# A change to a kernel

A Trainium2 kernel in raw Bass. Each change is traced through the code before it is run; then its result is given, and at the end why.

## The inputs

The reference program's inputs, by name, type and shape:

~~~text
x: float32 [100000, 128]
src: int32 [25000]
dst: int32 [25000]
edge_attr_4: float32 [25000, 4]
edge_attr_8: float32 [25000, 8]
edge_type_8: int32 [25000]
edge_weight: float32 [25000]
node_vec1: float32 [100000, 1]
node_vec1_n2: float32 [100000, 1]
L0_gnn_weight: float32 [128, 128]
L0_gnn_bias: float32 [128]
L1_gnn_W1: float32 [128, 128]
L1_gnn_b1: float32 [128]
L1_gnn_Wg: float32 [128, 128]
L1_gnn_att_src: float32 [1, 4, 32]
L1_gnn_att_dst: float32 [1, 4, 32]
L1_gnn_bias_g: float32 [128]
L1_gnn_W2: float32 [128, 128]
L1_gnn_b2: float32 [128]
L2_gnn_hyperedge_weight: float32 [20000]
L2_gnn_W: float32 [128, 128]
L2_gnn_b: float32 [128]
L3_gnn_w1_s: float32 [32, 32]
L3_gnn_w1_v: float32 [32, 32]
L3_gnn_Wfc1: float32 [8, 64]
L3_gnn_Wfc2: float32 [64, 128]
L3_gnn_w2_s: float32 [2, 32, 32]
L3_gnn_w2_v: float32 [2, 32, 32]
~~~

## The kernel

This version passes the check below. Parts that the changes do not touch are left out, as marked.

~~~python
import math
from contextlib import ExitStack
import concourse.bass as bass
from concourse import mybir
N, E, D = 100000, 25000, 128
M = 20000
H, C = 4, 32
MUL, NSC, HID = 32, 8, 64
P = 128
TILES = math.ceil(E / P)
EP = TILES * P
F = 256
LANES = EP // F
GROUP = 4
NG = TILES // GROUP
GE = GROUP * P
UNROLL = 4
ROW = 132
COL_A, COL_B, COL_HW, COL_DV = 128, 129, 130, 131
SPARE = UNROLL * GROUP * P
TABLE = N + 1 + SPARE
REC = 16
# ... lines 23 to 28 stand in the diff
PER_LANE = N // P
CHUNK = 11
NCHUNK = PER_LANE // CHUNK
LEFT = N - PER_LANE * P
DBUF = 3
SIGN = -2147483648
fp32 = mybir.dt.float32
i32 = mybir.dt.int32
class Group:
    def __init__(self, step, place):
        self.step, self.place = step, place
        self.g = step * UNROLL + place
        self.slot = place % 2
    def use(self, slots=2):
        return self.step * (UNROLL // slots) + self.place // slots
    def before(self, n=1):
# ... lines 45 to 78 left out
    def link(self, ins):
        self.need(self.done(ins))
# ... lines 81 to 98 left out
def build_gnn(nc, x, src, dst, edge_attr_4, edge_attr_8, edge_weight, node_vec1, node_vec1_n2,
# ... lines 100 to 103 left out
    AX = mybir.AxisListType
    rec_raw = nc.dram_tensor("rec_raw", (EP, REC), fp32).ap()
    rec_d = nc.dram_tensor("rec_d", (EP, REC), fp32).ap()
    keys_dram = {k: nc.dram_tensor(f"keys_{k}", (EP + 2,), fp32).ap() for k in ("dst", "clip", "src")}
    he_dram = nc.dram_tensor("he", (EP, D), fp32).ap()
    w_dram = nc.dram_tensor("edge_w", (P, TILES * 2 * D), fp32).ap()
    ctx = ExitStack()
    with ctx:
# ... lines 112 to 115 left out
        bank = [ctx.enter_context(nc.psum_tensor(f"bank{k}", [P, 512], fp32)) for k in range(8)]
        big = sb("big", [P, TILES * ROW])
        work = sb("work", [P, 14000])
        rec = sb("rec", [P, TILES * REC])
        rec_s = sb("rec_s", [P, TILES * 4])
        sc_s = sb("sc_s", [P, TILES * 4])
        sc_d = sb("sc_d", [P, TILES * 4])
        al = sb("al", [P, TILES * H])
        key_col = {k: sb(f"key_{k}", [P, TILES]) for k in ("dst", "clip", "src")}
        cnt_col = sb("cnt_col", [P, TILES])
        steps_down = sb("steps_down", [1, 1], i32)
        wt_col = sb("wt_col", [P, TILES])
        hsc_col = sb("hsc_col", [P, TILES])
        dvis_s = sb("dvis_s", [P, TILES])
        idx = {k: sb(f"idx_{k}", [P, TILES], i32)
               for k in ("e_d", "e_s", "src_d", "dst_d", "add_d", "dst_s", "last_s", "add_s")}
        ident = sb("ident", [P, P])
        pos = sb("pos", [P, F], i32)
# ... lines 134 to 152 left out
        rec_st = big[:, 0:4096]
        src_i, dst_i = big[:, 4096:4352].bitcast(i32), big[:, 4352:4608].bitcast(i32)
        wt_in, at4_in, at8_in = big[:, 4608:4864], big[:, 4864:5888], big[:, 5888:7936]
# ... lines 156 to 158 left out
        key_f, tmp_f = lane_bufs[6], lane_bufs[7]
        tmp_g = big[:, 10240:10496]
        next_i = tmp_g.bitcast(i32)
# ... lines 162 to 168 left out
        zeros = big[:, LB + ROW:LB + ROW + SPARE // P * ROW]
        assert LB + (SPARE // P + 1) * ROW <= TILES * ROW
        hw_last = wv_st[:, 95:96]
        worst = wv_st[:, 94:95]
        SC = 2400
        wk = [work[0:LANES, SC + k * F:SC + (k + 1) * F] for k in range(15)]
        keyl, prevl, nextl, sprev, snext, eqp, eqn, isl = wk[0:8]
        fa, fb, posf, trash = wk[8:12]
        clipl, clprev, clnext = wk[12:15]
        SC += 15 * F
        ends, endz, carry = (work[0:LANES, SC + 4 * k:SC + 4 * k + 4] for k in range(3))
        rows, run = work[0:4, SC + 16:SC + 272], work[0:4, SC + 272:SC + 372]
        SC += 384
        alb, fw, bw, tt4 = (work[0:LANES, SC + k * H * F:SC + (k + 1) * H * F] for k in range(4))
# ... lines 183 to 185 left out
        asked, answered = sem("pe_asked"), sem("pe_answered")
        pads_ready, raw_in, rec_ready, raw_stored = sem("pads_ready"), sem("raw_in"), sem("rec_ready"), sem("raw_stored")
# ... lines 188 to 192 left out
        keys_ready, keys_stored, keys_in = sem("keys_ready"), sem("keys_stored"), sem("keys_in")
        e_ready = sem("sorted_edges_ready")
        recs_ready, recs_stored = sem("recs_ready"), sem("recs_stored")
        exp_asked, exp_done = sem("exp_asked"), sem("exp_done")
        stage = sem("stage_done")
        flag_ready = sem("flag_ready")
# ... lines 199 to 204 left out
        def load_unsorted(eng):
            eng.wait_ge(flag_ready, 1)
# ... lines 207 to 295 left out
        def _(sp):
# ... lines 297 to 321 left out
            sp.dma_start(hw_last, hw[M - 1:M].partition_broadcast(P)).then_inc(dvec_in, 16)
# ... lines 323 to 325 left out
            sp.dma_start(nvh[full:full + 1, 0:rest], hw[full * PER_LANE:M].unsqueeze(0)).then_inc(dvec_in, 16)
# ... lines 327 to 337 left out
            sp.dma_start(left_rows[:, 0:D], x[P * PER_LANE:N, :]).then_inc(left_in, 16)
            sp.dma_start(left_rows[:, COL_A:COL_A + 1], node_vec1[P * PER_LANE:N, :]).then_inc(left_in, 16)
            sp.dma_start(left_rows[:, COL_B:COL_B + 1], node_vec1_n2[P * PER_LANE:N, :]).then_inc(left_in, 16)
            sp.wait_ge(left_sum, 1)
            sp.dma_start(table[P * PER_LANE:N, :], left_rows).then_inc(left_out, 16)
            sp.dma_start(table[N:N + 1, :], zeros[0:1, 0:ROW]).then_inc(left_out, 16)
            sp.dma_start(table[N + 1:TABLE, :].rearrange("(p r) c -> p (r c)", p=P), zeros[:, 0:SPARE // P * ROW]
# ... lines 345 to 374 left out
            def body(G):
                load_keys(sp, G, "clip", S2, "S2")
# ... lines 377 to 398 left out
        def _(pool):
# ... lines 400 to 404 left out
            g_.memset(ident[:, :], 0.0).then_inc(consts_ready, 1)
            g_.iota(pos[:, :], pattern=[[1, F]], base=0, channel_multiplier=F)
# ... lines 407 to 411 left out
            g_.affine_select(out=ident[:, :], in_=ident[:, :], compare_op=ALU.not_equal, fill=1.0, base=0,
                             pattern=[[-1, P]], channel_multiplier=1).then_inc(consts_ready, 1)
            taken = {"gather": 0, "add": 0}
# ... lines 415 to 445 left out
            def adds(name, of, ready=None, ring_=dl4_r):
                def move(G):
# ... lines 448 to 452 left out
                    for k in range(GROUP):
                        g_.indirect_dma_start(table[:, :], bass.IndirectOffsetOnAxis(ap=idxa_r[G.place][:, k:k + 1], axis=0),
                                              ring_[G.place][:, k * ROW:(k + 1) * ROW], None, compute_op=ALU.add
                                              ).then_inc(added.of(G), 16)
                return with_indices("add", of, name, move)
            pool.wait_ge(raw_stored, 16)
            unsorted = load_unsorted(pool)
            with pool.If(unsorted > 0):
                pool.wait_ge(e_ready, 1)
                for_groups(pool, gathers("P1", rec_raw, [idx["e_d"]], R["taken"], REC))
            with pool.If(unsorted < 1):
# ... lines 464 to 466 left out
            for_groups(pool, gathers("P2", rec_d, [idx["e_s"]], R["taken"], REC, done_before=NG))
            stage_end(pool, 1)
            for_groups(pool, gathers("S0", table, [idx["dst_s"]]))
            rows_in.wait_all(pool, "S0")
            for_groups(pool, adds("S0", [idx["add_s"]], ring_=rows_r))
            added.wait_all(pool, "S0")
            stage_end(pool, 2)
            for_groups(pool, gathers("S1", table, [idx["src_d"], idx["dst_d"]], S1["taken"], ring_=rows8_r))
            stage_end(pool, 3)
            stage_end(pool, 4)
            for_groups(pool, adds("S1b", [idx["add_d"]], S1b["kept"]))
            added.wait_all(pool, "S1b")
            stage_end(pool, 5)
            for_groups(pool, gathers("S2", table, [idx["src_d"]], S2["taken"]))
            stage_end(pool, 6)
            take = gathers("S3", he_dram, [idx["last_s"]], S3["sums"], D)
            add = adds("S3", [idx["add_s"]], S3["kept"], dl4h_r)
            def body(G):
                take(G)
                if G.from_(3):
                    add(G.before(3))
            for_groups(pool, body)
            for g in (NG - 3, NG - 2, NG - 1):
                add(group(g))
            added.wait_all(pool, "S3")
            stage_end(pool, 7)
            for_groups(pool, gathers("S4", table, [idx["src_d"]]))
            rows_in.wait_all(pool, "S4")
            for_groups(pool, adds("S4", [idx["add_d"]], ring_=rows_r))
# ... lines 496 to 498 left out
        def _(pe):
            T = nc.tensor
            count = [0]
            def asked_next():
                count[0] += 1
                pe.wait_ge(asked, count[0])
            def flip_blocks(of, cols_of, n_in, width):
                for b in range(2):
                    last = T.transpose(bank[0][0:width, b * n_in:(b + 1) * n_in], cols_of(of, b), ident[0:n_in, 0:n_in])
                last.then_inc(answered, 1)
            lane_blocks = lambda ap, b: ap[:, b * P:(b + 1) * P]
            col_blocks = lambda ap, b: ap[:, b::2]
            def carries(n, row):
                asked_next()
                T.transpose(bank[1][0:n, 0:LANES], ends[:, 0:n], ident[0:LANES, 0:LANES])
                T.transpose(bank[1][0:n, LANES:2 * LANES], endz[:, 0:n], ident[0:LANES, 0:LANES]).then_inc(answered, 1)
                asked_next()
# ... lines 516 to 521 stand in the diff
                T.transpose(bank[0][:, k * P:(k + 1) * P], wts[w][:, :], ident[:, :])
# ... lines 523 to 534 stand in the diff
                asked_next()
# ... lines 536 to 543 stand in the diff
                sort_transposes()
# ... lines 545 to 562 stand in the diff
            def sum_tiles(G, S, rhs, lhs, out, ready):
                pe.wait_ge(S["sel"], G.g + 1)
                if ready:
                    pe.wait_ge(S[ready], G.g + 1)
                if G.from_(2):
                    pe.wait_ge(S["chained"], G.g - 1)
                for t in range(GROUP):
                    last = T.matmul(out[:, t * P:(t + 1) * P], lhs[:, t * P:(t + 1) * P], rhs[:, t * P:(t + 1) * P],
                                    start=True, stop=True)
                return last
            def sums(G):
                pe.wait_ge(S0["selw"], G.g + 1)
                sum_tiles(G, S0, selw_r[G.slot], h_r[G.slot], bank[G.slot], "h")
                for t in range(GROUP):
                    last = T.matmul(bank[2 + G.slot][0:1, t * P:(t + 1) * P], small[G.slot][:, 64 + t:65 + t],
                                    sel_r[G.slot][:, t * P:(t + 1) * P], start=True, stop=True)
                last.then_inc(S0["sums"], 1)
            def delta(G):
# ... lines 581 to 583 left out
                for t in range(GROUP):
                    T.matmul(bank[4 + G.slot][:, t * P:(t + 1) * P], uT_r[G.slot][:, t * P:(t + 1) * P],
                             wts["W0"][:, :], start=True, stop=True)
                for t in range(GROUP):
                    last = T.matmul(bank[6 + G.slot][:, t:t + 1], row_r[G.slot][0:1, t * P:(t + 1) * P], one[0:1, 0:1],
# ... lines 589 to 597 left out
            def turn(G):
# ... lines 599 to 601 left out
                for t in range(W8):
                    last = T.transpose(bank[t // 4][:, t % 4 * P:(t % 4 + 1) * P], h8[G.slot][:, t * P:(t + 1) * P], ident[:, :])
                last.then_inc(S1["hT"], 1)
            def first(G):
# ... lines 606 to 608 left out
                for k in range(2):
                    last = T.matmul(bank[2 + k][:, :], wts["W1T"][:, :], hT8[:, k * 512:(k + 1) * 512], start=True, stop=True)
                last.then_inc(S1["xx"], 1)
            def second(G):
# ... lines 613 to 616 left out
                for t in range(GROUP):
                    T.matmul(bank[4][:, t * P:(t + 1) * P], xxT8[:, t * P:(t + 1) * P], wts["WgT"][:, :], start=True, stop=True)
                for t in range(GROUP):
                    o = bank[5][:, t * H:(t + 1) * H]
                    T.matmul(o, xxT8[:, t * P:(t + 1) * P], attw[:, 0:4], start=True, stop=False)
                    last = T.matmul(o, xxT8[:, 512 + t * P:512 + (t + 1) * P], attw[:, 4:8], start=False, stop=True)
# ... lines 623 to 631 left out
            asked_next()
            alc = al[:, :].rearrange("p (t h) -> p t h", h=H)
            for h in range(H):
                for b in range(2):
                    c0 = (h % 2) * F + b * P
                    last = T.transpose(bank[2 + h // 2][0:LANES, c0:c0 + P], alc[:, b::2, h], ident[:, :])
            last.then_inc(answered, 1)
            carries(H, fwd_row)
            carries(H, bwd_row)
            carries(H, fwd_row)
            carries(H, bwd_row)
            asked_next()
            for h in range(H):
                for b in range(2):
                    c0 = (h % 2) * TILES + b * LANES
                    last = T.transpose(bank[2 + h // 2][:, c0:c0 + LANES], tt4[:, h * F + b * P:h * F + (b + 1) * P],
                                       ident[0:LANES, 0:LANES])
            last.then_inc(answered, 1)
# ... lines 650 to 652 left out
            def delta(G):
# ... lines 654 to 656 left out
                for t in range(GROUP):
                    o = bank[4 + G.slot][:, t * P:(t + 1) * P]
                    T.matmul(o, one[0:1, :], negc1[0:1, :], start=True, stop=False)
                    last = T.matmul(o, z_r[G.slot][:, t * P:(t + 1) * P], wts["W2T"][:, :], start=False, stop=True)
# ... lines 661 to 671 left out
            def turn(G):
# ... lines 673 to 675 left out
                for t in range(GROUP):
                    last = T.transpose(bank[4 + G.slot][:, t * P:(t + 1) * P], uT_r[G.slot][:, t * P:(t + 1) * P], ident[:, :])
# ... lines 678 to 688 left out
            def delta(G):
# ... lines 690 to 692 left out
                for t in range(GROUP):
                    last = T.matmul(bank[2][:, t * P:(t + 1) * P], uT_r[G.slot][:, t * P:(t + 1) * P],
                                    wts["L2T"][:, :], start=True, stop=True)
                last.then_inc(S3["delta"], 1)
            def net_in(G):
                pe.wait_ge(S3["at"], G.g + 1)
                for t in range(GROUP):
                    last = T.transpose(bank[3][0:NSC, t * P:(t + 1) * P], small[G.slot][:, t * NSC:(t + 1) * NSC], ident[:, :])
                last.then_inc(S3["atT"], 1)
            def net_mid(G):
                pe.wait_ge(S3["atTs"], G.g + 1)
                T.matmul(bank[5][0:HID, :], fc1[:, :], row_r[0][0:NSC, :], start=True, stop=True).then_inc(S3["fc"], 1)
            def net_out(G):
# ... lines 706 to 708 left out
                for t in range(GROUP):
                    last = T.matmul(bank[6][:, t * P:(t + 1) * P], z_r[0][0:HID, t * P:(t + 1) * P], fc2[:, :],
# ... lines 711 to 722 left out
            def turn(G):
# ... lines 724 to 726 left out
                for t in range(GROUP):
                    last = T.transpose(bank[0][:, t * P:(t + 1) * P], h_r[G.slot][:, t * P:(t + 1) * P], ident[:, :])
                last.then_inc(S4["hT"], 1)
            def linear(G):
# ... lines 731 to 733 left out
                for t in range(GROUP):
                    last = T.matmul(bank[1 + G.slot][:, t * P:(t + 1) * P], hT_s[:, t * P:(t + 1) * P], wts["B1"][:, :],
# ... lines 736 to 770 left out
        def _(act):
# ... lines 772 to 774 left out
            for to, of, c in ((src_i, src, 1), (dst_i, dst, 1), (wt_in, edge_weight, 1)):
                act.dma_start(to[0:full, :], of[0:full * F].rearrange("(q f) -> q f", f=F)).then_inc(raw_in, 16)
                act.dma_start(to[full:full + 1, 0:rest], of[full * F:E].unsqueeze(0)).then_inc(raw_in, 16)
            full, rest = (E - 1) // F, (E - 1) % F
            act.dma_start(next_i[0:full, :], dst[1:full * F + 1].rearrange("(q f) -> q f", f=F)).then_inc(raw_in, 16)
            act.dma_start(next_i[full:full + 1, 0:rest], dst[full * F + 1:E].unsqueeze(0)).then_inc(raw_in, 16)
            full, rest = E // F, E % F
            for to, of, c in ((at4_in, edge_attr_4, 4), (at8_in, edge_attr_8, 8)):
                act.dma_start(to[0:full, :], of[0:full * F, :].rearrange("(q f) c -> q (f c)", f=F)).then_inc(raw_in, 16)
                act.dma_start(to[full:full + 1, 0:rest * c], of[full * F:E, :].rearrange("(q f) c -> q (f c)", q=1)
                              ).then_inc(raw_in, 16)
            act.wait_ge(rec_ready, 1)
            act.dma_start(rec_raw.rearrange("(q f) c -> q (f c)", f=F), rec_st[0:LANES, :]).then_inc(raw_stored, 16)
# ... lines 788 to 795 left out
            unsorted = load_unsorted(act)
# ... lines 797 to 803 left out
            def exchange_keys(which, n_keys, n_done):
                act.wait_ge(keys_ready, n_keys)
# ... lines 806 to 811 left out
            def neighbours(which, n):
                k = keys_dram[which]
                act.dma_start(prevl, k[0:EP].rearrange("(q f) -> q f", f=F)).then_inc(keys_in, 16)
                act.dma_start(nextl, k[2:EP + 2].rearrange("(q f) -> q f", f=F)).then_inc(keys_in, 16)
                act.wait_ge(keys_in, 32 * n)
# ... lines 817 to 819 left out
            act.wait_ge(recs_ready, 1)
# ... lines 821 to 847 left out
            def weigh(G):
                act.wait_ge(S0["sel"], G.g + 1)
                w4 = cols4(rec_s, G, 16)
                for t in range(GROUP):
                    c = slice(t * P, (t + 1) * P)
                    last = S_.mul(selw_r[G.slot][:, c], sel_r[G.slot][:, c], w4[:, 4 * t + R_W:4 * t + R_W + 1])
# ... lines 854 to 899 left out
            act.dma_start(keyl, keys_dram["dst"][1:EP + 1].rearrange("(q f) -> q f", f=F)).then_inc(keys_in, 16)
            neighbours_again = keys_dram["dst"]
            act.dma_start(prevl, neighbours_again[0:EP].rearrange("(q f) -> q f", f=F)).then_inc(keys_in, 16)
            act.dma_start(nextl, neighbours_again[2:EP + 2].rearrange("(q f) -> q f", f=F)).then_inc(keys_in, 16)
            act.wait_ge(keys_in, 32 * 2 + 48)
# ... lines 905 to 956 left out
            def attrs(G):
                if G.from_(2):
                    act.wait_ge(S3["atT"], G.g - 1)
                S_.copy(small[G.slot][:, 0:GROUP * NSC].rearrange("p (t c) -> p t c", c=NSC),
                       cols4(rec, G, GROUP * REC).rearrange("p (t c) -> p t c", c=REC)[:, :, R_A8:R_A8 + NSC]
# ... lines 962 to 1012 left out
        def _(dve):
            V = nc.vector
            order = Order(dve, vec)
            link, done, need = order.link, order.done, order.need
            count = [0]
            def ask(ins):
                count[0] += 1
                ins.then_inc(asked, 1)
                dve.wait_ge(answered, count[0])
            link(V.memset(src_i, N))
            link(V.memset(dst_i, N))
            link(V.memset(next_i, N))
            link(V.memset(wt_in, 0.0))
# ... lines 1026 to 1032 stand in the diff
            ask(V.tensor_copy(wts["lbgB"][:, :], lbg.broadcast_to([P, P])))
            link(V.tensor_copy(attw[:, :], bank[1][:, 0:8]))
            for k, w in enumerate(("W1T", "WgT", "L2T")):
                b = {"W1T": 0, "WgT": 1, "L2T": 3}[w]
                link(V.tensor_copy(wts[w][:, :], bank[0][:, b * P:(b + 1) * P]))
            ask(V.tensor_copy(wts["W2T"][:, :], bank[0][:, 2 * P:3 * P]))
            link(V.tensor_scalar(negc1[:, :], bank[1][0:1, 128:256], -1.0, None, ALU.mult))
            link(V.tensor_tensor(wts["K1"][:, :], wts["K1"][:, :], bank[1][:, 128:256], ALU.add))
            link(V.tensor_tensor(wts["K1"][:, :], wts["K1"][:, :], wts["K2"][:, :], ALU.add))
            link(V.tensor_tensor(wts["C"][:, :], wts["C"][:, :], wts["K1"][:, :], ALU.add))
            link(V.tensor_scalar(wts["B1"][:, :], wts["B1"][:, :], 1.0 / math.sqrt(MUL), None, ALU.mult))
            out_scale = 1.0 / math.sqrt(2.0 * MUL) / math.sqrt(16.0)
            for k, b in enumerate(("B2a", "B2b")):
                link(V.tensor_scalar(wts[b][0:32, 0:32], wts[b][0:32, 0:32],
                                     out_scale if k == 0 else out_scale / math.sqrt(3.0), None, ALU.mult))
                for a in range(3):
# ... lines 1049 to 1066 stand in the diff
            link(V.tensor_tensor(gray, gray, pos[:, :], ALU.bitwise_xor))
            def to_int(ap):
                return ap.bitcast(i32)
            def turn_signs(k):
                of, by = (pos[:, :], 30) if k == 0 else (gray, 31 - k)
                link(V.tensor_scalar(flip, of, by, SIGN, ALU.logical_shift_left, ALU.bitwise_and))
                link(V.tensor_tensor(to_int(sort_b[0]), to_int(sort_b[0]), flip, ALU.bitwise_xor))
            def step(bufs, b, dist, ask_pe=False):
                x_ = bufs[b].rearrange("p (n two d) -> p n two d", two=2, d=dist)
                y_ = bufs[1 - b].rearrange("p (n two d) -> p n two d", two=2, d=dist)
                done(V.tensor_tensor(y_[:, :, 0, :], x_[:, :, 0, :], x_[:, :, 1, :], ALU.min))
                ins = V.tensor_tensor(y_[:, :, 1, :], x_[:, :, 0, :], x_[:, :, 1, :], ALU.max)
                if ask_pe:
# ... lines 1080 to 1086 stand in the diff
                link(V.tensor_scalar(m_i, tmp_f, float(LEAST), None, ALU.add))
                link(V.scalar_tensor_tensor(to_int(sort_b[0]), m_i, LOG, pos[:, :], ALU.logical_shift_left, ALU.bitwise_or))
                link(V.tensor_scalar(m_i, kf, float(MID), None, ALU.is_lt))
                link(V.scalar_tensor_tensor(to_int(sort_b[0]), m_i, 31, to_int(sort_b[0]), ALU.logical_shift_left, ALU.bitwise_or))
                turn_signs(0)
                for k in range(1, LOG + 1):
                    b = 0
                    if k <= 8:
                        dists = [1 << j for j in range(k - 1, -1, -1)]
# ... lines 1096 to 1101 stand in the diff
                        for_ask = V.tensor_copy(sort_a[1][:, 0:1], sort_b[0][:, 0:1])
                        ask(for_ask)
                        link(V.tensor_copy(sort_a[0].rearrange("p (q b) -> p b q", b=2),
                                           bank[0][:, 0:F].rearrange("p (b q) -> p b q", b=2)))
                        a = 0
                        for j in range(k - 1, 7, -1):
                            step(sort_a, a, (1 << j) // P, ask_pe=(j == 8))
# ... lines 1109 to 1116 stand in the diff
                ask(V.tensor_copy(sort_a[1][:, 0:1], sort_b[0][:, 0:1]))
                link(V.tensor_copy(sort_a[0].rearrange("p (q b) -> p b q", b=2),
                                   bank[0][:, 0:F].rearrange("p (b q) -> p b q", b=2)))
            def unpack(edge_idx, n):
                link(V.tensor_scalar(to_int(tmp_g)[:, 0:TILES], to_int(sort_a[0])[:, 0:TILES], (1 << LOG) - 1, None,
                                     ALU.bitwise_and))
                V.tensor_scalar(edge_idx[:, :], to_int(tmp_g)[:, 0:TILES], float(EP - 1), None, ALU.min).then_inc(e_ready, 1)
                s_i = to_int(sort_b[0])[0:LANES, :]
                link(V.tensor_scalar(to_int(tmp_f)[0:LANES, :], s_i, LOG, 0xffff, ALU.logical_shift_right, ALU.bitwise_and))
                link(V.tensor_scalar(fa, to_int(tmp_f)[0:LANES, :], float(-LEAST), None, ALU.add))
                link(V.tensor_scalar(to_int(tmp_f)[0:LANES, :], s_i, 31, None, ALU.logical_shift_right))
                link(V.tensor_scalar(fb, to_int(tmp_f)[0:LANES, :], -2.0, 1.0, ALU.mult, ALU.add))
                link(V.tensor_tensor(fa, fa, fb, ALU.mult))
                V.tensor_scalar(keyl, fa, float(MID), None, ALU.add).then_inc(keys_ready, 1)
                dve.wait_ge(keys_ready, n)
            def to_cols(ins, out, dt_copy=True):
                ask(ins)
                link(V.tensor_copy(out.rearrange("p (q b) -> p b q", b=2),
                                   bank[0][:, 0:TILES].rearrange("p (b q) -> p b q", b=2)))
            def run_flags(k_, p_, n_):
                done(V.tensor_tensor(sprev, k_, p_, ALU.is_equal))
                done(V.tensor_tensor(snext, k_, n_, ALU.is_equal))
                done(V.tensor_scalar(eqp, k_, p_[:, 0:1], None, ALU.is_equal))
                done(V.tensor_scalar(eqn, k_, n_[:, F - 1:F], None, ALU.is_equal))
                link(V.tensor_tensor(isl, k_, n_, ALU.not_equal))
            def carries(n, first, ends_of, z_of, op1, op0, initial, forward):
                link(V.tensor_copy(ends[:, 0:n], ends_of))
                ask(V.tensor_copy(endz[:, 0:n], z_of.broadcast_to([LANES, n])))
                done(V.memset(run[0:n, :], initial))
                link(V.tensor_copy(rows[0:n, 0:2 * LANES], bank[1][0:n, 0:2 * LANES]))
                if forward:
                    ask(V.tensor_tensor_scan(run[0:n, 1:LANES + 1], rows[0:n, LANES:2 * LANES], rows[0:n, 0:LANES],
                                             initial, op0, op1))
                else:
                    ask(V.tensor_tensor_scan(run[0:n, LANES - 1::-1], rows[0:n, 2 * LANES - 1:LANES - 1:-1],
                                             rows[0:n, LANES - 1::-1], initial, op0, op1))
                link(V.tensor_copy(carry[:, 0:n], bank[1][0:LANES, 256:256 + n]))
# ... lines 1154 to 1157 left out
            def run_sums(v, out, n):
                for h in range(n):
                    last = V.tensor_tensor_scan(head(out, h), sprev, head(v, h), 0.0, ALU.mult, ALU.add)
                    done(last)
                need(order.off)
                carries(n, 0, ends_of(out, n, F - 1), eqp[:, F - 1:F], ALU.add, ALU.mult, 0.0, True)
                for h in range(n):
                    done(V.scalar_tensor_tensor(head(out, h), eqp, carry[:, h:h + 1], head(out, h), ALU.mult, ALU.add))
                need(order.off)
            def spread_last(v, out, n):
                for h in range(n):
                    done(V.tensor_tensor_scan(head(out, h)[:, ::-1], snext[:, ::-1], head(v, h)[:, ::-1], 0.0,
                                              ALU.mult, ALU.add))
                need(order.off)
                carries(n, 0, ends_of(out, n, 0), eqn[:, 0:1], ALU.add, ALU.mult, 0.0, False)
                for h in range(n):
                    done(V.scalar_tensor_tensor(head(out, h), eqn, carry[:, h:h + 1], head(out, h), ALU.mult, ALU.add))
                need(order.off)
            def targets(add_idx):
                link(V.tensor_tensor(fa, keyl, trash, ALU.subtract))
                link(V.tensor_tensor(fa, fa, isl, ALU.mult))
                to_cols(V.tensor_tensor(fa, fa, trash, ALU.add), add_idx[:, :])
# ... lines 1180 to 1183 left out
            chunks = [0]
            def dense_chunks(n):
                for k in range(chunks[0], min(chunks[0] + n, NCHUNK)):
                    d_ = dense[k % DBUF]
                    r = slice(k * CHUNK, (k + 1) * CHUNK)
                    dve.wait_ge(dense_in[k % DBUF], 16 * (k // DBUF + 1))
                    V.tensor_copy(d_[:, :, COL_A], nv1[:, r])
                    V.tensor_copy(d_[:, :, COL_B], nv2[:, r])
                    V.tensor_copy(d_[:, :, COL_HW], nvh[:, r])
                    V.tensor_tensor(d_[:, :, 0:D], d_[:, :, 0:D], over(wts["C"][:, :], CHUNK), ALU.add).then_inc(dense_sum, 1)
                chunks[0] = min(chunks[0] + n, NCHUNK)
            def dense_rest():
                dense_chunks(NCHUNK)
                dve.wait_ge(left_in, 48)
                done(V.tensor_copy(left_rows[:, COL_HW:COL_HW + 1], hw_last[0:LEFT, :]))
                done(V.memset(left_rows[:, COL_DV:COL_DV + 1], 0.0))
                done(V.tensor_copy(zeros[0:1, COL_HW:COL_HW + 1], hw_last[0:1, :]))
                V.tensor_tensor(left_rows[:, 0:D], left_rows[:, 0:D], wts["C"][0:LEFT, :], ALU.add).then_inc(left_sum, 1)
# ... lines 1202 to 1208 stand in the diff
                link_, order.off = order.off, start
                V.tensor_copy(keyl, key_f[0:LANES, :]).then_inc(keys_ready, 1)
                dve.wait_ge(keys_ready, 1)
                dve.sem_inc(e_ready, 1)
                dve.sem_inc(asked, count[0] - start_asked)
# ... lines 1214 to 1254 stand in the diff
                dense_rest()
            with dve.If(unsorted > 0):
                dve.sem_inc(vec, order.off - start)
            to_cols(V.tensor_copy(fb, keyl), key_col["src"][:, :])
            dve.wait_ge(keys_in, 64)
            run_flags(keyl, prevl, nextl)
            targets(idx["add_s"])
            dve.wait_ge(R["taken"], 2 * NG)
            rs = rec_s[:, :].rearrange("p (t c) -> p t c", c=4)
            link(V.tensor_copy(idx["dst_s"][:, :], rs[:, :, R_DST]))
            link(V.tensor_copy(idx["last_s"][:, :], rs[:, :, R_LAST]))
            stage_end(dve, 1)
# ... lines 1267 to 1277 left out
            def scales(G, S, tiles, weight=None):
# ... lines 1279 to 1281 left out
                if weight is not None:
                    link(V.tensor_tensor(s[:, 0:tiles], s[:, 0:tiles], weight, ALU.mult))
                V.scalar_tensor_tensor(s[:, 8:8 + tiles], s[:, 80:80 + 2 * tiles:2], -1.0, s[:, 0:tiles],
                                       ALU.mult, ALU.mult).then_inc(S["norm"], 1)
            def matrices(G, S, which, name):
# ... lines 1287 to 1289 left out
                done(V.tensor_tensor(t4(sel_r[G.slot]), here, wide(cols4(key_col[which], G)), ALU.is_equal))
                V.tensor_tensor(t4(ind_r[G.slot]), here, wide(k[:, 0:GE:P]), ALU.is_equal).then_inc(S["sel"], 1)
            def chain(G, S, banks, ring_, free, first=(), lag=2):
# ... lines 1293 to 1295 left out
                for t in range(GROUP):
                    for k, b in enumerate(banks):
# ... lines 1298 to 1304 left out
                        ins = V.scalar_tensor_tensor(ring_[G.slot][:, o + t * P:o + (t + 1) * P],
                                                     ind_r[G.slot][:, t * P:(t + 1) * P], before,
                                                     b[:, t * P:(t + 1) * P], ALU.mult, ALU.add)
# ... lines 1308 to 1325 left out
            def chains(G):
# ... lines 1327 to 1329 left out
                for t in range(GROUP):
# ... lines 1331 to 1337 left out
                    done(V.scalar_tensor_tensor(row_r[G.slot][0:1, c], ind_r[G.slot][0:1, c], d0,
                                                bank[2 + G.slot][0:1, c], ALU.mult, ALU.add))
                    ins = V.scalar_tensor_tensor(uT_r[G.slot][:, c], ind_r[G.slot][:, c], u0, bank[G.slot][:, c],
                                                 ALU.mult, ALU.add)
# ... lines 1342 to 1357 left out
            def logits(G):
# ... lines 1359 to 1361 left out
                V.scalar_tensor_tensor(cols4(al, G, 16), small[G.slot][:, 112:128], 0.2, small[G.slot][:, 112:128],
                                       ALU.mult, ALU.max).then_inc(S1["logits"], 1)
# ... lines 1364 to 1386 left out
            link(V.tensor_scalar(hsc_col[:, :], key_col["dst"][:, :], float(M), None, ALU.is_lt))
            link(V.tensor_tensor(wt_col[:, :], wt_col[:, :], hsc_col[:, :], ALU.mult))
            link(V.tensor_scalar(hsc_col[:, :], cnt_col[:, :], 1.0, None, ALU.max))
            link(V.reciprocal(hsc_col[:, :], hsc_col[:, :]))
            link(V.tensor_tensor(hsc_col[:, :], hsc_col[:, :], d4[:, :, 2], ALU.mult))
            link(V.tensor_tensor(rec3[:, :, R_A4:R_A4 + 4], rec3[:, :, R_A4:R_A4 + 4], wide(s4[:, :, 0], 4), ALU.mult))
            stage_end(dve, 3)
            dve.wait_ge(keys_in, 64 + 48)
            run_flags(keyl, prevl, nextl)
            ask(V.tensor_copy(fb, keyl))
            for k in range(2):
                done(V.tensor_copy(alb[:, 512 * k:512 * (k + 1)], bank[2 + k][0:LANES, :]))
            need(order.off)
            link(V.tensor_scalar(fa, sprev, 1.0, BIG_NUM, ALU.subtract, ALU.mult))
            link(V.tensor_scalar(fb, eqp, 1.0, BIG_NUM, ALU.subtract, ALU.mult))
            for h in range(H):
                done(V.tensor_tensor_scan(head(fw, h), fa, head(alb, h), -BIG_NUM, ALU.add, ALU.max))
            need(order.off)
            carries(H, 0, ends_of(fw, H, F - 1), fb[:, F - 1:F], ALU.max, ALU.add, -BIG_NUM, True)
            for h in range(H):
                done(V.scalar_tensor_tensor(head(fw, h), fb, carry[:, h:h + 1], head(fw, h), ALU.add, ALU.max))
            need(order.off)
            h4 = lambda ap: ap.rearrange("p (h f) -> p h f", h=H)
            link(V.tensor_tensor(h4(fw), h4(fw), over(isl, H), ALU.mult))
            spread_last(fw, bw, H)
            V.tensor_tensor(alb, alb, bw, ALU.subtract).then_inc(exp_asked, 1)
            dve.wait_ge(exp_done, 1)
            run_sums(alb, fw, H)
            link(V.tensor_tensor(h4(fw), h4(fw), over(isl, H), ALU.mult))
            spread_last(fw, bw, H)
            link(V.tensor_scalar(bw, bw, 1e-16, None, ALU.add))
            link(V.reciprocal(bw, bw))
            ask(V.tensor_tensor(tt4, alb, bw, ALU.mult))
            alc = al[:, :].rearrange("p (q b h) -> p h b q", b=2, h=H)
            for h in range(H):
                c0 = (h % 2) * TILES
                link(V.tensor_copy(alc[:, h], bank[2 + h // 2][:, c0:c0 + TILES].rearrange("p (b q) -> p b q", b=2)))
# ... lines 1424 to 1504 left out
            def features(G):
# ... lines 1506 to 1517 left out
                V.tensor_tensor(f[:, :, 0:4, :], e_[:, :, 0:32].unsqueeze(2).broadcast_to([P, GROUP, 4, MUL]),
                                w[:, :, 0:4, :], ALU.mult).then_inc(S4["feat"], 1)
# ... lines 1520 to 1554 left out
~~~

## The check

Each version is built for the chip and then run in the instruction-level simulator with its race detector on. The run must end, and the outputs must be finite and agree with the reference within bounds. A version can fail by a data race, a semaphore race, a deadlock, NaN or inf, wrong values, a read of memory that it has not written, or a refusal by the build. The simulator fills memory that was never written with NaN and refuses most reads of bytes that still belong to an earlier tile. The race detector takes semaphore waits and drains, with what follows from them, as order. Queue order serves between TensorE's matmuls and transposes, except in the row-tile case below; on another engine it does not order a compute instruction's write after an earlier compute instruction's read, whatever the distance. It also counts as data races, when nothing orders them, two engines on one PSUM bank and 32-partition quadrant, reads included; two matmuls from different row tiles of one tiling mode into one bank and quadrant; and two Pool instructions in which different Q7 cores both read or both write the same 16 partitions, the cores being counted from each operand's start partition. A wait on an engine's compute instruction covers its earlier compute instructions. Most reads of SBUF or PSUM bytes last written under another tensor's name are refused, padding included.

## Change 1, to the kernel above

~~~diff
--- before.py
+++ after.py
@@ -23,6 +23,7 @@
 R_SRC, R_DST, R_W, R_LAST, R_A4, R_A8 = 0, 1, 2, 3, 4, 8
 LOG = 15
 MID = N // 2
+RUNS_AT = 12
 LEAST = 256
 BIG_NUM = 1.0e30
 EPS = 1e-5
@@ -516,6 +517,8 @@
                 T.transpose(bank[1][0:LANES, 256:256 + n], row[0:n, :], ident[0:n, 0:n]).then_inc(answered, 1)
             fwd_row, bwd_row = run[:, 0:LANES], run[:, 1:LANES + 1]
             pe.wait_ge(consts_ready, 2)
+            asked_next()
+            T.matmul(bank[1][0:1, 0:P], worst, ident[:, :], start=True, stop=True).then_inc(answered, 1)
             pe.wait_ge(weights_in, 16 * N_WEIGHTS)
             asked_next()
             for k, w in enumerate(("W1", "Wg", "W2", "L2")):
@@ -523,12 +526,13 @@
             T.matmul(bank[1][:, 0:8], wts["Wg"][:, :], att[:, :], start=True, stop=True).then_inc(answered, 1)
             asked_next()
             T.matmul(bank[1][:, 128:256], wts["lbgB"][:, :], wts["W2T"][:, :], start=True, stop=True).then_inc(answered, 1)
-            def sort_transposes():
+            def sort_transposes(between=lambda k: None):
                 for k in range(9, LOG + 1):
                     asked_next()
                     flip_blocks(sort_b[0], lane_blocks, P, P)
                     asked_next()
                     flip_blocks(sort_a[(k - 8) % 2], col_blocks, P, P)
+                    between(k)
                 asked_next()
                 flip_blocks(sort_b[0], lane_blocks, P, P)
             def to_cols(ap):
@@ -536,8 +540,6 @@
                 for b in range(2):
                     last = T.transpose(bank[0][:, b * LANES:(b + 1) * LANES], ap[:, b * P:(b + 1) * P], ident[0:LANES, 0:LANES])
                 last.then_inc(answered, 1)
-            asked_next()
-            T.matmul(bank[1][0:1, 0:P], worst, ident[:, :], start=True, stop=True).then_inc(answered, 1)
             unsorted = load_unsorted(pe)
             before = count[0]
             with pe.If(unsorted > 0):
@@ -545,18 +547,20 @@
             with pe.If(unsorted < 1):
                 pe.sem_inc(answered, count[0] - before)
             to_cols(keyl)
-            to_cols(fa)
-            to_cols(clipl)
-            carries(1, bwd_row)
-            to_cols(fb)
-            carries(1, fwd_row)
-            to_cols(fa)
             asked_next()
             for b in range(2):
                 last = T.transpose(bank[0][0:LANES, b * P:(b + 1) * P],
                                    rec[:, :].rearrange("p (t c) -> p t c", c=REC)[:, b::2, R_SRC], ident[:, :])
             last.then_inc(answered, 1)
-            sort_transposes()
+            def runs_by_dst(k):
+                if k == RUNS_AT:
+                    to_cols(fa)
+                    to_cols(clipl)
+                    carries(1, bwd_row)
+                    to_cols(fb)
+                    carries(1, fwd_row)
+                    to_cols(fa)
+            sort_transposes(runs_by_dst)
             to_cols(keyl)
             to_cols(fa)
             stage_end(pe, 1)
@@ -1026,7 +1030,19 @@
             link(V.memset(at4_in, 0.0))
             link(V.memset(at8_in, 0.0))
             V.memset(zeros, 0.0).then_inc(pads_ready, 1)
+            dve.wait_ge(raw_in, 16 * 12)
             dve.wait_ge(consts_ready, 2)
+            r16 = rec_st.rearrange("p (f c) -> p f c", c=REC)
+            link(V.tensor_copy(r16[:, :, R_SRC], src_i))
+            link(V.tensor_copy(r16[:, :, R_DST], dst_i))
+            link(V.tensor_copy(r16[:, :, R_W], wt_in))
+            link(V.memset(r16[:, :, R_LAST], 0.0))
+            link(V.tensor_copy(r16[:, :, R_A4:R_A4 + 4], at4_in.rearrange("p (f c) -> p f c", c=4)))
+            V.tensor_copy(r16[:, :, R_A8:R_A8 + 8], at8_in.rearrange("p (f c) -> p f c", c=8)).then_inc(rec_ready, 1)
+            link(V.tensor_copy(key_f, dst_i))
+            link(V.tensor_tensor(tmp_f, key_f, next_i, ALU.is_gt))
+            ask(V.tensor_reduce(worst, tmp_f, AX.X, ALU.max))
+            V.tensor_reduce(steps_down[:, :], bank[1][0:1, 0:P], AX.X, ALU.max).then_inc(flag_ready, 1)
             dve.wait_ge(weights_in, 16 * N_WEIGHTS)
             bg, lbg = cols[:, 1:2], cols[:, 2:3]
             link(V.scalar_tensor_tensor(lbg, bg, 0.01, bg, ALU.mult, ALU.max))
@@ -1049,18 +1065,6 @@
                     r = slice(32 + 32 * a, 64 + 32 * a)
                     link(V.tensor_scalar(wts[b][r, 32 + a:P:3], wv_st[r, 32 * k:32 * k + 32], out_scale, None, ALU.mult))
             link(V.tensor_scalar(fc2[:, :], fc2[:, :], 1.0 / math.sqrt(HID), None, ALU.mult))
-            dve.wait_ge(raw_in, 16 * 12)
-            r16 = rec_st.rearrange("p (f c) -> p f c", c=REC)
-            link(V.tensor_copy(r16[:, :, R_SRC], src_i))
-            link(V.tensor_copy(r16[:, :, R_DST], dst_i))
-            link(V.tensor_copy(r16[:, :, R_W], wt_in))
-            link(V.memset(r16[:, :, R_LAST], 0.0))
-            link(V.tensor_copy(r16[:, :, R_A4:R_A4 + 4], at4_in.rearrange("p (f c) -> p f c", c=4)))
-            V.tensor_copy(r16[:, :, R_A8:R_A8 + 8], at8_in.rearrange("p (f c) -> p f c", c=8)).then_inc(rec_ready, 1)
-            link(V.tensor_copy(key_f, dst_i))
-            link(V.tensor_tensor(tmp_f, key_f, next_i, ALU.is_gt))
-            ask(V.tensor_reduce(worst, tmp_f, AX.X, ALU.max))
-            V.tensor_reduce(steps_down[:, :], bank[1][0:1, 0:P], AX.X, ALU.max).then_inc(flag_ready, 1)
             dve.wait_ge(dvec_in, 48)
             V.tensor_copy(nvh, hw_last.broadcast_to([P, PER_LANE])).then_inc(dense_ready, 1)
             link(V.tensor_scalar(gray, pos[:, :], 1, None, ALU.logical_shift_right))
@@ -1080,7 +1084,7 @@
                     ask(ins)
                 else:
                     link(ins)
-            def sort(kf, between=lambda k: None):
+            def sort(kf, pause, between=lambda k: None):
                 m_i = to_int(tmp_g)
                 link(V.tensor_scalar(tmp_f, kf, float(-MID), None, ALU.add))
                 link(V.scalar_tensor_tensor(tmp_f, tmp_f, -1.0, tmp_f, ALU.mult, ALU.max))
@@ -1096,6 +1100,8 @@
                         for d_ in dists:
                             step(sort_b, b, d_)
                             b = 1 - b
+                        if k >= 4:
+                            pause()
                         if b:
                             link(V.tensor_copy(sort_b[0], sort_b[1]))
                     else:
@@ -1109,8 +1115,11 @@
                             a = 1 - a
                         link(V.tensor_copy(sort_b[0], bank[0][:, 0:F]))
                         for j in range(7, -1, -1):
+                            if j in (7, 3):
+                                pause()
                             step(sort_b, b, 1 << j)
                             b = 1 - b
+                        pause()
                     if k < LOG:
                         turn_signs(k)
                     between(k)
@@ -1202,7 +1211,7 @@
             unsorted = load_unsorted(dve)
             start, start_asked = order.off, count[0]
             with dve.If(unsorted > 0):
-                sort(key_f, lambda k: dense_chunks(0 if k <= 8 else 3))
+                sort(key_f, lambda: dense_chunks(1))
                 unpack(idx["e_d"], 1)
                 dense_rest()
             with dve.If(unsorted < 1):
@@ -1214,41 +1223,43 @@
                 dve.sem_inc(vec, link_ - start)
                 order.off = link_
             to_cols(V.tensor_copy(fb, keyl), key_col["dst"][:, :])
-            dve.wait_ge(keys_in, 32)
-            run_flags(keyl, prevl, nextl)
-            link(V.tensor_scalar(to_int(posf), pos[0:LANES, :], SPARE - 1, None, ALU.bitwise_and))
-            link(V.tensor_scalar(trash, to_int(posf), float(N + 1), None, ALU.add))
-            link(V.tensor_copy(posf, pos[0:LANES, :]))
-            targets(idx["add_d"])
-            link(V.tensor_scalar(clprev, prevl, float(M - 1), None, ALU.min))
-            link(V.tensor_scalar(clnext, nextl, float(M - 1), None, ALU.min))
-            V.tensor_scalar(clipl, keyl, float(M - 1), None, ALU.min).then_inc(keys_ready, 1)
-            dve.wait_ge(keys_ready, 2)
-            to_cols(V.tensor_copy(fb, clipl), key_col["clip"][:, :])
-            run_flags(clipl, clprev, clnext)
-            link(V.tensor_tensor(fa, posf, isl, ALU.mult))
-            spread_last(fa, fb, 1)
             rec3 = rec[:, :].rearrange("p (t c) -> p t c", c=REC)
             dve.wait_ge(R["taken"], NG)
-            ask(V.tensor_copy(fa, fb))
-            V.tensor_copy(rec3[:, :, R_LAST].rearrange("p (q b) -> p b q", b=2),
-                          bank[0][:, 0:TILES].rearrange("p (b q) -> p b q", b=2)).then_inc(recs_ready, 1)
-            dve.wait_ge(recs_ready, 1)
-            link(V.tensor_scalar(fb, keyl, float(M), None, ALU.is_lt))
-            run_sums(fb, fa, 1)
-            to_cols(V.tensor_copy(clnext, fa), cnt_col[:, :])
-            link(V.tensor_copy(idx["src_d"][:, :], rec3[:, :, R_SRC]))
-            link(V.tensor_copy(idx["dst_d"][:, :], rec3[:, :, R_DST]))
             done(V.memset(key_f, float(N)))
             ask(V.memset(tmp_g[:, 0:1], 0.0))
             link(V.tensor_copy(key_f[0:LANES, :], bank[0][0:LANES, 0:F]))
+            chunks[0] = 0
+            def pause():
+                with dve.If(unsorted < 1):
+                    dense_chunks(1)
+            def runs_by_dst(k):
+                if k != RUNS_AT:
+                    return
+                dve.wait_ge(keys_in, 32)
+                run_flags(keyl, prevl, nextl)
+                link(V.tensor_scalar(to_int(posf), pos[0:LANES, :], SPARE - 1, None, ALU.bitwise_and))
+                link(V.tensor_scalar(trash, to_int(posf), float(N + 1), None, ALU.add))
+                link(V.tensor_copy(posf, pos[0:LANES, :]))
+                targets(idx["add_d"])
+                link(V.tensor_scalar(clprev, prevl, float(M - 1), None, ALU.min))
+                link(V.tensor_scalar(clnext, nextl, float(M - 1), None, ALU.min))
+                V.tensor_scalar(clipl, keyl, float(M - 1), None, ALU.min).then_inc(keys_ready, 1)
+                dve.wait_ge(keys_ready, 2)
+                to_cols(V.tensor_copy(fb, clipl), key_col["clip"][:, :])
+                run_flags(clipl, clprev, clnext)
+                link(V.tensor_tensor(fa, posf, isl, ALU.mult))
+                spread_last(fa, fb, 1)
+                ask(V.tensor_copy(fa, fb))
+                V.tensor_copy(rec3[:, :, R_LAST].rearrange("p (q b) -> p b q", b=2),
+                              bank[0][:, 0:TILES].rearrange("p (b q) -> p b q", b=2)).then_inc(recs_ready, 1)
+                dve.wait_ge(recs_ready, 1)
+                link(V.tensor_scalar(fb, keyl, float(M), None, ALU.is_lt))
+                run_sums(fb, fa, 1)
+                to_cols(V.tensor_copy(clnext, fa), cnt_col[:, :])
+                link(V.tensor_copy(idx["src_d"][:, :], rec3[:, :, R_SRC]))
+                link(V.tensor_copy(idx["dst_d"][:, :], rec3[:, :, R_DST]))
+            sort(key_f, pause, runs_by_dst)
             dve.wait_ge(keys_stored, 96)
-            chunks[0] = 0
-            def dense_between(k):
-                if k > 9:
-                    with dve.If(unsorted < 1):
-                        dense_chunks(3)
-            sort(key_f, dense_between)
             unpack(idx["e_s"], 3)
             start = order.off
             with dve.If(unsorted < 1):
~~~

### Trace

1. Hunks in order.
 - Constant `RUNS_AT = 12`.
 - PE: the `worst` matmul (bank 1, row 0, columns 0:128) moves ahead of `weights_in`.
 - PE: `sort_transposes` gains `between`.
 - PE: the old `worst` request goes.
 - PE: the `rec` transpose moves right behind `to_cols(keyl)`; the six dst-run calls move into `runs_by_dst`, at k = 12.
 - DVE: `raw_in` wait, `rec_st` build, `worst` and `steps_down` move before the weights.
 - DVE: `sort` gains `pause`, one dense chunk per call, for both sorts.
 - DVE: the dst-run block moves into the second sort. The `R["taken"]` wait and `key_f` reload move before it; `keys_stored` 96 moves behind it.

2. Start-up handshake. DVE: `pads_ready`, then `raw_in` 192. ACT issues 3·2 + 2 + 2·2 = 12 loads, so 192 is reachable. Their issue cannot need the weight arithmetic on any printed line; ACT lines 772-774 are left out. First `ask` is now `tensor_reduce(worst)`; PE's first `asked_next()` is the `worst` matmul. Second is `lbgB` against the four transposes, third `W2T` against `lbgB` x `W2T`. The sequence matches.

3. Operands of that matmul. `worst` is [128,1], `ident` [128,128], output [1,128] in one bank. `ident` is complete at `consts_ready` 2, which PE takes immediately before. `worst` is column 94 of `wv_st`. Could a weight DMA still be landing there? The load line is hidden; printed reads use `wv_st[r, 32k:32k+32]`, columns 0 to 63, and the DMA of `hw_last` owns column 95. No printed line puts a load on column 94.

4. Bank 1 reuse. `steps_down` reads bank 1 with an increment on `flag_ready` only. PE next writes bank 1 at `bank[1][:, 0:8]`, after asked = 2. That request sits on a later DVE instruction, and a wait on it covers the earlier reduce. The intervening transposes use bank 0. Closed by `ask(V.tensor_copy(wts["lbgB"]...))`.

5. Buffers written earlier: `rec_st` = big 0:4096, `key_f`, `tmp_f`. Printed weight arithmetic touches `wts`, `cols`, `attw`, `negc1`, `fc2`, `wv_st`. The addresses of `wv_st` and `cols` are not printed, so aliasing with `rec_st` cannot be examined; the early `zeros`, `src_i` and `at8_in` pads already share `big` without a weight wait. `tmp_g` holds `next_i` until the `is_gt`, which is linked, and the sort comes later.

6. First sort, unsorted path. Pauses: k = 4..8 give 5; k = 9..15 give three each (j = 7, j = 3, end), 21. Total 26 chunks against NCHUNK = 71. `dense_rest` finishes 45. Chunk k waits `dense_in[k % 3]` at 16·(k//3+1), the same values as before. `dense_sum` still rises once per chunk. Dense chunks add nothing to `vec`, so `order.off` and the compensation `sem_inc(vec, link_ - start)` keep their meaning.

7. Does a pause break a sort step? It stands between linked steps. At k = 8 eight steps return b to 0; at k = 7 b is 1, and the pause precedes the linked copy to `sort_b[0]`. Chunks touch `d_`, `nv1`, `nv2`, `nvh`, `C`; none is a named sort buffer. The first two dense loads needed no finished chunk earlier, and chunks already ran inside this same sort at k ≥ 9, so their space was already live beside these lane buffers.

8. Second sort, sorted path. `chunks[0] = 0` precedes it, and no dense call lies between the reset and the sort. Each pause wraps one chunk in `dve.If(unsorted < 1)`; no `done` or `ask` is inside, hence no count differs by branch. Closing `dense_rest` takes 45 chunks and its `done` increments are balanced by `sem_inc(vec, order.off - start)`.

9. PE against DVE after the first sort.
 - `to_cols(keyl)` with `tensor_copy(fb, keyl)`.
 - `rec` transpose with `ask(V.memset(tmp_g[:, 0:1]))`.
 - k = 9, 10, 11: two requests each.
 - k = 12: two flips, then DVE asks from `targets` (`fa`), `clipl`, `spread_last` (two, backward), `fb`, `run_sums` (two, forward), `cnt_col` (`fa`). PE: `to_cols(fa)`, `to_cols(clipl)`, `carries(1, bwd_row)`, `to_cols(fb)`, `carries(1, fwd_row)`, `to_cols(fa)`. These agree.
 - k = 13..15, then the last flip.

10. State across the interruption at k = 12. Eight steps j = 7..0 leave b = 0, and `turn_signs(12)` is linked before `between(12)`. The live data is `sort_b[0]` in SBUF; bank 0 was copied out by a linked copy, so `to_cols` may overwrite it. The run block writes `fa, fb, posf, trash, isl, sprev, snext, eqp, eqn, clip*`, `ends`, `endz`, `carry`, `rows` and `run`, all in `work`, and besides them `idx`, `key_col`, `cnt_col` and the R_LAST column of `rec`; `tmp_g` and `tmp_f` lie in or are named with `big`. `gray` and `flip` are placed on hidden lines. Nothing printed overlaps.

11. `keys_stored` 96 now follows the sort. The sources of the key DMAs are `keyl` and `clipl`. The sort writes neither; `unpack(idx["e_s"], 3)` overwrites `keyl` after that wait. Order is kept.

12. `key_f` reload. Write-after-read: on the unsorted path the last `key_f` read is linked; on the sorted path `tensor_copy(keyl, key_f)` is followed by the wait on `keys_ready` 1. The padding memset precedes the answered ask, then the copy is linked. `rec` column R_SRC is read after `R["taken"]` NG; the later R_LAST write hits other columns.

13. Deadlock question: DVE now waits `R["taken"]` at NG = 49 before it raises `keys_ready` to 2. If ACT took the P1 rows only behind its clip exchange, this would be a cycle. Pool's P1 gathers need only `e_ready` 1, already raised. ACT lines 797-803 and 817-819, which hold the takes and exchange calls, are left out, so the printed lines show no cycle. Of the `keys_ready` counts, `keys_in` 32 needs only 1. ACT's `recs_ready` wait lies behind both exchanges, and DVE reaches it without needing P2.

14. `idx["src_d"]`, `idx["dst_d"]`, `add_d` and `cnt_col` are now filled later, but still before `stage_end(dve, 1)`, and their first printed consumers come in later stages.

15. Weighing: request order, counts and bank reuse close on printed lines. The riskiest access is `worst` in `wv_st` before `weights_in`, with bank 1 closed by the `lbgB` ask; the riskiest wait is `R["taken"]` ahead of the clip keys, resting on hidden ACT order. No failure follows from the visible code, so a pass is expected.

Verdict before the run: it passes the check (chance of passing: 75 in 100).

### Result

The version failed with a semaphore race.

~~~text
SemaphoreRace: PE (I-3503) increments semaphore 104:pe_answered from 3 to 18 and is not ordered after DVE (I-7062)'s wait for it >= 3, which can be met by PE (I-3441) (incremented it to 3) and also by this update: on hardware the wait may pass after either.
~~~

## Trying a fix

PE's increment from 3 to 18 is `pe.sem_inc(answered, count[0] - before)` on the sorted path: seven pairs of sort requests and a last one make 15. DVE's wait for 3 belongs to its third `ask`, the copy to `wts["lbgB"]` being the second and the one to `wts["W2T"]` the third. Formerly the `worst` request came last, and `flag_ready` followed its answered wait, so `load_unsorted(pe)` ordered the bulk increment. The change makes `worst` the first request; `flag_ready` now precedes asks 2 and 3. PE can answer the third and add 15 before DVE's wait passes. A signal to PE issued after that wait would order the addition. DVE's sorted branch already supplies one: it adds the same 15 to `asked`, taking it to 18. Waiting there leaves the early flag in place.

~~~diff
--- before.py
+++ after.py
@@ -546,4 +546,5 @@
                 sort_transposes()
             with pe.If(unsorted < 1):
+                pe.wait_ge(asked, count[0])
                 pe.sem_inc(answered, count[0] - before)
             to_cols(keyl)
~~~

`asked` reaches 18 only through DVE's bulk increment, which follows its wait for answer 3, so PE's addition is ordered after that wait. DVE needs no new PE answer before raising it, so no cycle appears on printed lines. The next `asked` increment follows the counted ones on DVE. The unsorted path is untouched. What remains is a second fault hidden so far, chiefly the earlier `R["taken"]` wait against left-out ACT lines, or an alias of the early `rec_st`. Chance of passing: 80 in 100.

The patched version passed the check.

The run confirms that `pe.wait_ge(asked, count[0])` removes the reported race, and that neither the earlier `R["taken"]` wait nor the early `rec_st` fails the check; the patched version was not run on a chip. It cures the fault. It gives up only PE's head start in the skipped branch: the next request, `to_cols(keyl)`, waits for 19 anyway. All of change 1 stays, and the printed lines show no other place to mend.

## Why change 1 failed

The deciding rule behind the message concerns a wait for at least a count: an increment that it did not count, and that can meet it in place of one that it counted, must be ordered after the wait, or after the increments that it counted. PE's bulk increment had neither. Before the change, the wait in `load_unsorted(pe)` gave the first of these.

A chip can be harmed (not run). The PSUM page of the Trainium skill says that a sequencer's semaphore operation waits only for dispatch of earlier work. The 15 could land on 2 while the `lbgB` matmul is in flight; 17 satisfies the wait, and DVE reads `bank[1][:, 128:256]` early. If 3 lands first, this wait is harmless.

The trace in hindsight. Step 2 matched the first three requests, declared "The sequence matches" and stopped. Step 9 resumed "after the first sort". No step visited PE's `with pe.If(unsorted < 1)` path, the one printed place where PE raises `answered` without `asked_next()`. Step 6 treated only DVE's side: the 26 chunks and the `vec` compensation.

It was assumed that moving the flag changed only when it rises. Its second role, as an ordering edge for PE's branch, was never listed.

Step 4 closed bank 1 only for `steps_down`; its later read by `negc1` depends on the wait that can pass early. Step 15's claim that "request order, counts and bank reuse close on printed lines" was therefore false, and so was its "No failure follows from the visible code". Step 13's "need only `e_ready` 1" leaves out the printed `pool.wait_ge(raw_stored, 16)`; that had no part in this failure. The doubt that it ranked as the riskiest wait, `R["taken"]`, did not fail in the patched version. The recounted figures (12 loads, 49 groups, 26 + 45 = 71 chunks) hold.

To carry over. When a change moves the raising of a flag that lets another engine enter a branch, list the handshake waits that the old place had already put behind it. Check each catch-up `sem_inc` in the skipped branch against every wait on that semaphore that can still be pending.
